# A change to a kernel

A Trainium2 kernel in raw Bass. Each change is traced through the code before it is run; then its result is given, and at the end why.

## The inputs

From the reference program:

~~~python
kernel_name = 'mk_dlrm_tower_d1_rec_r8_e1b013'
~~~

The reference program's inputs, by name, type and shape:

~~~text
r_dense_features: float32 [2048, 128]
ids: int32 [2048, 26]
tbl_0: float32 [125000, 128]
tbl_1: float32 [1000, 128]
tbl_2: float32 [12500, 128]
tbl_3: float32 [1250, 128]
tbl_4: float32 [1000, 128]
tbl_5: float32 [1000, 128]
tbl_6: float32 [12500, 128]
tbl_7: float32 [1250, 128]
tbl_8: float32 [1000, 128]
tbl_9: float32 [1250, 128]
tbl_10: float32 [1000, 128]
tbl_11: float32 [12500, 128]
tbl_12: float32 [12500, 128]
tbl_13: float32 [12500, 128]
tbl_14: float32 [1000, 128]
tbl_15: float32 [1000, 128]
tbl_16: float32 [12500, 128]
tbl_17: float32 [1000, 128]
tbl_18: float32 [12500, 128]
tbl_19: float32 [1000, 128]
tbl_20: float32 [1000, 128]
tbl_21: float32 [1250, 128]
tbl_22: float32 [1250, 128]
tbl_23: float32 [1250, 128]
tbl_24: float32 [12500, 128]
tbl_25: float32 [1250, 128]
W_top1: float32 [607, 512]
b_top1: float32 [512]
W_top2: float32 [512, 256]
b_top2: float32 [256]
W_top3: float32 [256, 1]
~~~

## The kernel

This version passes the check below.

~~~python
import concourse.bass as bass
from concourse import mybir
from contextlib import ExitStack
NUM_TABLES = 26
FEATURES = NUM_TABLES + 1
DIM = 128
P = 128
BATCH = 2048
CHUNK = 256
CHUNKS = BATCH // CHUNK
TILES_PER_CHUNK = CHUNK // P
HIDDEN1, HIDDEN2 = 512, 256
ROWS = [125000, 1000, 12500, 1250, 1000, 1000, 12500, 1250, 1000, 1250, 1000, 12500, 12500, 12500,
        1000, 1000, 12500, 1000, 12500, 1000, 1000, 1250, 1250, 1250, 12500, 1250]
PICKED = [1, 4, 5, 8, 10, 14]
GATHERED = [f for f in range(NUM_TABLES) if f not in PICKED]
PICK_ROWS = 1000
PICK_PARTS = 125
PICK_PER_PART = PICK_ROWS // PICK_PARTS
ONEHOTS = (len(PICKED) + 1) // 2
HALVES = [range(ONEHOTS), range(ONEHOTS, len(PICKED))]
AHEAD = 2
ORDER = [0] + [1 + f for f in GATHERED] + [1 + f for f in PICKED]
MOVED = 1 + len(GATHERED)
POSITIONS = 32
GROUP = 4
GROUPS = [list(range(a, min(a + GROUP, MOVED))) for a in range(0, MOVED, GROUP)]
BLOCKS = 4
SLOTS = 7
SECONDS = FEATURES - 1
QUADS = 8
GRAM_GROUPS = P // (BLOCKS * QUADS)
L1_BLOCKS, L2_BLOCKS = HIDDEN1 // P, HIDDEN2 // P
def slots_of(j):
    return min(SLOTS, SECONDS - SLOTS * j)
def build(nc, dense, ids, ids_rows, tables, w_pairs, w_dense, b1, w2, b2, w3, identity, row_ids, out):
    fp32, fp32r, i32 = mybir.dt.float32, mybir.dt.float32r, mybir.dt.int32
    ALU = mybir.AluOpType
    ACT = mybir.ActivationFunctionType
    N = len(PICKED)
    NG = len(GROUPS)
    assert NG % 2 == 0, "each bank of transposes serves every second group"
    HALF = NG // 2
    ctx = ExitStack()
    with ctx:
        def sb(name, shape, dt):
            return ctx.enter_context(nc.sbuf_tensor(name, shape, dt))
        def sem(name):
            return ctx.enter_context(nc.semaphore(name))
        idx = sb("idx", [P, 2, NUM_TABLES], i32)
        rows = sb("rows", [P, 2, MOVED, DIM], fp32)
        xt = sb("xt", [P, 2, P, POSITIONS], fp32)
        pairs = sb("pairs", [P, SLOTS, P], fp32)
        pairs_high = sb("pairs_high", [P, SLOTS, CHUNK], fp32r)
        pairs_low = sb("pairs_low", [P, SLOTS, CHUNK], fp32r)
        dense_high = sb("dense_high", [P, CHUNK], fp32r)
        dense_low = sb("dense_low", [P, CHUNK], fp32r)
        hidden = sb("hidden", [P, 4, CHUNK], fp32)
        h1, h2 = hidden[:, 0:2, :], hidden[:, 2:4, :]
        h1_high = sb("h1_high", [P, L1_BLOCKS, CHUNK], fp32r)
        h1_low = sb("h1_low", [P, L1_BLOCKS, CHUNK], fp32r)
        wp_high = sb("wp_high", [P, L1_BLOCKS, SLOTS, P], fp32r)
        wp_low = sb("wp_low", [P, L1_BLOCKS, SLOTS, P], fp32r)
        wd_high = sb("wd_high", [P, HIDDEN1], fp32r)
        wd_low = sb("wd_low", [P, HIDDEN1], fp32r)
        w2_high = sb("w2_high", [P, L1_BLOCKS, HIDDEN2], fp32r)
        w2_low = sb("w2_low", [P, L1_BLOCKS, HIDDEN2], fp32r)
        w3s = sb("w3s", [P, L2_BLOCKS], fp32)
        b1s = sb("b1s", [P, L1_BLOCKS], fp32)
        b2s = sb("b2s", [P, L2_BLOCKS], fp32)
        ident = sb("ident", [P, P], fp32)
        row_id = sb("row_id", [PICK_PARTS, PICK_PER_PART], fp32)
        tab_high = sb("tab_high", [PICK_PARTS, N, PICK_PER_PART, DIM], fp32r)
        tab_low = sb("tab_low", [PICK_PARTS, N, PICK_PER_PART, DIM], fp32r)
        ids32 = sb("ids32", [PICK_PARTS, N, CHUNK], i32)
        onehot = sb("onehot", [PICK_PARTS, ONEHOTS, PICK_PER_PART, CHUNK], fp32r)
        tab_raw = xt[0:PICK_PARTS, :, :, :].rearrange("p c s f -> p (c s f)").rearrange(
            "p (u n) -> p u n", n=PICK_PER_PART * DIM)
        w_raw = sb("w_raw", [P, L1_BLOCKS * HIDDEN2], fp32)
        y = w_raw[0:1, 0:CHUNK]
        raw = {"pairs": pairs[:].rearrange("p k s -> p (k s)"), "hidden": hidden[:].rearrange("p m s -> p (m s)"),
               "w_raw": w_raw[:]}
        BLOCK_HELD = ["pairs", "hidden", "w_raw", "hidden"]
        CUTS = [(BLOCK_HELD[m], w_pairs[m], SLOTS * P, wp_high[:, m, :, :].rearrange("p k n -> p (k n)"),
                 wp_low[:, m, :, :].rearrange("p k n -> p (k n)")) for m in range(L1_BLOCKS)]
        CUTS += [("w_raw", w_dense, 2 * HIDDEN1, wd_high[:], wd_low[:]),
                 ("hidden", w2, L1_BLOCKS * HIDDEN2, w2_high[:].rearrange("p k n -> p (k n)"),
                  w2_low[:].rearrange("p k n -> p (k n)"))]
        DENSE_CUT = L1_BLOCKS
        wd_sum = raw["w_raw"][:, 0:HIDDEN1]
        p_tr = ctx.enter_context(nc.psum_tensor("p_tr", [P, 2, GROUP, P], fp32))
        p_gram = ctx.enter_context(nc.psum_tensor("p_gram", [P, 2, QUADS, P], fp32))
        p_out = ctx.enter_context(nc.psum_tensor("p_out", [P, 2, 512], fp32))
        idx_loaded = [sem(f"idx_loaded{c}") for c in range(2)]
        dense_loaded = [sem(f"dense_loaded{c}") for c in range(2)]
        rows_free = sem("rows_free")
        gathered = [[sem(f"gathered{c}_{g}") for g in range(NG)] for c in range(2)]
        ids_loaded = [sem(f"ids_loaded{h}") for h in range(2)]
        ident_loaded = sem("ident_loaded")
        row_id_loaded = sem("row_id_loaded")
        tab_loaded = [sem(f"tab_loaded{u}") for u in range(N)]
        weights_loaded = sem("weights_loaded")
        raw_loaded = [sem(f"raw_loaded{n}") for n in range(len(CUTS))]
        w_highs = sem("w_highs")
        w_lows = sem("w_lows")
        wd_added = sem("wd_added")
        zeroed = sem("zeroed")
        tab_highs = sem("tab_highs")
        tab_lows = sem("tab_lows")
        onehot_ready = sem("onehot_ready")
        transposed = [sem(f"transposed{b}") for b in range(2)]
        tr_taken = [sem(f"tr_taken{b}") for b in range(2)]
        gram_ready = sem("gram_ready")
        gram_taken = {"act": sem("gram_taken_act"), "dve": sem("gram_taken_dve")}
        highs_cut = sem("highs_cut")
        lows_cut = sem("lows_cut")
        h1_highs = sem("h1_highs")
        h1_lows = sem("h1_lows")
        out_ready = [sem(f"out_ready{b}") for b in range(2)]
        out_taken = [sem(f"out_taken{b}") for b in range(2)]
        y_stored = sem("y_stored")
        def wait(eng, s, count):
            if not isinstance(count, int) or count > 0:
                eng.wait_ge(s, count)
        def tr_count(i, c, g):
            return (2 * i + c) * HALF + g // 2
        def gram_count(i, c, k):
            return (TILES_PER_CHUNK * i + c) * GRAM_GROUPS + k
        PICK_USES = [(N + 1) // 2, N // 2]
        L1_USES = L1_BLOCKS // 2
        LAYER_USES = [L1_USES + 1 + 1, L1_USES + 1]
        def out_count(i, b, stage, n=0):
            before = {"pick": 0, "l1": PICK_USES[b], "l2": PICK_USES[b] + L1_USES,
                      "l3": PICK_USES[b] + L1_USES + 1}[stage]
            steps = 0 if isinstance(i, int) and i == 0 else i * PICK_USES[b] + (i - 1) * LAYER_USES[b]
            if isinstance(i, int) and i == CHUNKS and stage != "pick":
                before -= PICK_USES[b]
            return steps + before + n
        block = ctx.enter_context(nc.Block())
        @block.sync
        def _(sp):
            def load_indices(i, c):
                if not (isinstance(i, int) and i == 0):
                    wait(sp, transposed[0], tr_count(i - 1, c, NG))
                    wait(sp, transposed[1], tr_count(i - 1, c, NG))
                sp.dma_start(idx[:, c, :], ids[bass.ds(i * CHUNK + c * P, P), :]).then_inc(idx_loaded[c], 16)
            def load_dense(i, c):
                sp.dma_start(rows[:, c, 0, :], dense[bass.ds(i * CHUNK + c * P, P), :]).then_inc(dense_loaded[c], 16)
            def load_tile(i, c):
                load_indices(i, c)
                load_dense(i, c)
            def load_ids(i, half):
                if not (isinstance(i, int) and i == 0):
                    wait(sp, onehot_ready, N * (i - 1) + HALVES[half][-1] + 1)
                for u in HALVES[half]:
                    sp.dma_start(ids32[:, u, :],
                                 ids_rows[PICKED[u]:PICKED[u] + 1, bass.ds(i * CHUNK, CHUNK)]
                                 .to_broadcast([PICK_PARTS, CHUNK])).then_inc(ids_loaded[half], 16)
            load_indices(0, 0)
            for u in range(N):
                sp.dma_start(tab_raw[:, u, :], tables[PICKED[u]].rearrange("(p k) d -> p (k d)", k=PICK_PER_PART)
                             ).then_inc(tab_loaded[u], 16)
                if u == 0:
                    sp.dma_start(row_id[:], row_ids).then_inc(row_id_loaded, 16)
                    load_ids(0, 0)
            load_ids(0, 1)
            load_dense(0, 0)
            sp.dma_start(ident[:], identity).then_inc(ident_loaded, 16)
            load_tile(0, 1)
            with sp.Fori(1, CHUNKS) as i:
                load_ids(i, 0)
                load_tile(i, 0)
                load_ids(i, 1)
                load_tile(i, 1)
        @block.gpsimd
        def _(pool):
            def gather_tile(i, c):
                wait(pool, idx_loaded[c], 16 * (i + 1))
                for g, group in enumerate(GROUPS):
                    if not (isinstance(i, int) and i == 0):
                        wait(pool, transposed[g % 2], tr_count(i - 1, c, g) + 1)
                        pool.sem_inc(rows_free, 1)
                    for pos in group:
                        if pos:
                            f = GATHERED[pos - 1]
                            pool.indirect_dma_start(
                                rows[:, c, pos, :], None, tables[f],
                                bass.IndirectOffsetOnAxis(idx[:, c, f:f + 1], 0)).then_inc(gathered[c][g], 16)
            for c in range(TILES_PER_CHUNK):
                gather_tile(0, c)
            with pool.Fori(1, CHUNKS) as i:
                for c in range(TILES_PER_CHUNK):
                    gather_tile(i, c)
        @block.tensor
        def _(pe):
            def claim(i, b, stage, n=0):
                wait(pe, out_taken[b], out_count(i, b, stage, n))
            def pick(i, picks):
                for u in picks:
                    claim(i, u % 2, "pick", u // 2)
                    wait(pe, onehot_ready, N * i + u + 1)
                    if isinstance(i, int) and i == 0:
                        wait(pe, tab_lows, u + 1)
                    for k in range(PICK_PER_PART):
                        for part in (tab_high, tab_low):
                            last = nc.tensor.matmul(p_out[:, u % 2, 0:CHUNK], part[:, u, k, :],
                                                    onehot[:, u % ONEHOTS, k, :],
                                                    start=(k == 0 and part is tab_high),
                                                    stop=(k == PICK_PER_PART - 1 and part is tab_low))
                    last.then_inc(out_ready[u % 2], 1)
            def transpose(i, c, groups):
                for g in groups:
                    group = GROUPS[g]
                    if g == 0:
                        wait(pe, dense_loaded[c], 16 * (i + 1))
                    n_dma = len([pos for pos in group if pos])
                    wait(pe, gathered[c][g], 16 * n_dma * (i + 1))
                    wait(pe, tr_taken[g % 2], tr_count(i, c, g))
                    for q, pos in enumerate(group):
                        last = nc.tensor.transpose(p_tr[:, g % 2, q, :], rows[:, c, pos, :], ident[:])
                    last.then_inc(transposed[g % 2], 1)
            def gram_tile(i, c):
                if c == 0:
                    for b in range(2):
                        wait(pe, out_taken[b], out_count(i, b, "l1"))
                for b in range(2):
                    wait(pe, tr_taken[b], tr_count(i, c, NG))
                x = xt[:, c, :, :].rearrange("p (k q s) f -> p k q s f", s=BLOCKS, q=QUADS)
                for k in range(GRAM_GROUPS):
                    for taken in gram_taken.values():
                        wait(pe, taken, gram_count(i, c, k - 1))
                    for q in range(QUADS):
                        last = nc.tensor.matmul(p_gram[:, k % 2, q, 0:BLOCKS * SECONDS], x[:, k, q, :, :].rearrange("p s f -> p (s f)"),
                                                x[:, k, q, :, 1:1 + SECONDS], start=True, stop=True)
                    last.then_inc(gram_ready, 1)
            def layer1(i, m):
                if m == 0:
                    wait(pe, highs_cut, 2 * TILES_PER_CHUNK * i)
                claim(i, m % 2, "l1", m // 2)
                cols = slice(m * P, (m + 1) * P)
                terms = [(wd_high[:, cols], wd_low[:, cols], dense_high[:], dense_low[:])]
                terms += [(wp_high[:, m, k, :], wp_low[:, m, k, :], pairs_high[:, k, :], pairs_low[:, k, :])
                          for k in range(SLOTS)]
                for k, (w_high, w_low, x_high, x_low) in enumerate(terms):
                    nc.tensor.matmul(p_out[:, m % 2, 0:CHUNK], w_high, x_high, start=(k == 0), stop=False)
                    nc.tensor.matmul(p_out[:, m % 2, 0:CHUNK], w_low, x_high, start=False, stop=False)
                if m == 0:
                    wait(pe, lows_cut, 2 * TILES_PER_CHUNK * i)
                for k, (w_high, w_low, x_high, x_low) in enumerate(terms):
                    last = nc.tensor.matmul(p_out[:, m % 2, 0:CHUNK], w_high, x_low, start=False,
                                            stop=(k == SLOTS))
                last.then_inc(out_ready[m % 2], 1)
            def layer2(i, m):
                if m == 0:
                    for b in range(2):
                        wait(pe, out_taken[b], out_count(i, b, "l2"))
                    wait(pe, h1_highs, L1_BLOCKS * i)
                cols = slice(m * P, (m + 1) * P)
                for k in range(L1_BLOCKS):
                    nc.tensor.matmul(p_out[:, m, 0:CHUNK], w2_high[:, k, cols], h1_high[:, k, :],
                                     start=(k == 0), stop=False)
                    nc.tensor.matmul(p_out[:, m, 0:CHUNK], w2_low[:, k, cols], h1_high[:, k, :],
                                     start=False, stop=False)
                if m == 0:
                    wait(pe, h1_lows, L1_BLOCKS * i)
                for k in range(L1_BLOCKS):
                    last = nc.tensor.matmul(p_out[:, m, 0:CHUNK], w2_high[:, k, cols], h1_low[:, k, :],
                                            start=False, stop=(k == L1_BLOCKS - 1))
                last.then_inc(out_ready[m], 1)
            def layer3(i):
                for b in range(2):
                    wait(pe, out_taken[b], out_count(i, b, "l3"))
                for k in range(L2_BLOCKS):
                    last = nc.tensor.matmul(p_out[0:1, 0, 0:CHUNK], w3s[:, k:k + 1], h2[:, k, :],
                                            start=(k == 0), stop=(k == L2_BLOCKS - 1))
                last.then_inc(out_ready[0], 1)
            thirds = [range(at, at + 2) for at in range(0, NG, 2)]
            def step(i, layers=True, last=False):
                pick(i, HALVES[0][AHEAD:])
                for n, groups in enumerate(thirds):
                    if isinstance(i, int) and n == 0:
                        wait(pe, ident_loaded, 16)
                    transpose(i, 0, groups)
                    pick(i, HALVES[1][n:n + 1])
                if layers:
                    for m in range(L1_BLOCKS):
                        layer1(i, m)
                else:
                    wait(pe, zeroed, 2)
                gram_tile(i, 0)
                for m, groups in enumerate(thirds):
                    transpose(i, 1, groups)
                    if layers and m < L2_BLOCKS:
                        layer2(i, m)
                if layers:
                    layer3(i)
                if not last:
                    pick(i + 1, HALVES[0][:AHEAD])
                gram_tile(i, 1)
            pick(0, HALVES[0][:AHEAD])
            step(0, layers=False)
            wait(pe, weights_loaded, 3 * 16)
            wait(pe, w_lows, len(CUTS))
            with pe.Fori(1, CHUNKS - 1) as i:
                step(i)
            step(CHUNKS - 1, last=True)
            for m in range(L1_BLOCKS):
                layer1(CHUNKS, m)
            for m in range(L2_BLOCKS):
                layer2(CHUNKS, m)
            layer3(CHUNKS)
        def copy_group(copy, c, g, done):
            group = GROUPS[g]
            src = p_tr[:, g % 2, 0:len(group), :].rearrange("p f s -> p s f")
            copy(xt[:, c, :, group[0]:group[-1] + 1], src).then_inc(done, 1)
        def copy_gram(copy, k, blocks, done):
            x = pairs[:].rearrange("p g (k q s) -> p g k s q", s=BLOCKS, q=QUADS)
            for s in blocks:
                for j in range(BLOCKS):
                    n = slots_of(j)
                    at = s * SECONDS + SLOTS * j
                    last = copy(x[32 * j:32 * j + 32, 0:n, k, s, :],
                                p_gram[32 * s:32 * s + 32, k % 2, :, at:at + n].rearrange("p q g -> p g q"))
            last.then_inc(done, 1)
        @block.scalar
        def _(act):
            copy = nc.scalar.copy
            def load_raw(n):
                held, dram, width, _, _ = CUTS[n]
                before = [m for m in range(n) if CUTS[m][0] == held]
                if before:
                    act.wait_ge(w_lows, before[-1] + 1)
                act.dma_start(raw[held][:, 0:width], dram).then_inc(raw_loaded[n], 16)
            for u in range(N):
                act.wait_ge(tab_loaded[u], 16)
                copy(tab_high[:, u, :, :].rearrange("p k d -> p (k d)"), tab_raw[:, u, :]).then_inc(tab_highs, 1)
            for n in range(3):
                load_raw(n)
            for to, of in ((b1s, b1), (b2s, b2), (w3s, w3)):
                act.dma_start(to[:], of).then_inc(weights_loaded, 16)
            def cut_weights(cuts):
                for n in cuts:
                    held, _, width, high, _ = CUTS[n]
                    if n == DENSE_CUT:
                        act.wait_ge(wd_added, 1)
                        copy(high, wd_sum).then_inc(w_highs, 1)
                    else:
                        act.wait_ge(raw_loaded[n], 16)
                        copy(high, raw[held][:, 0:width]).then_inc(w_highs, 1)
            def take_picked(i, picks):
                for u in picks:
                    b = u % 2
                    act.wait_ge(out_ready[b], out_count(i, b, "pick", u // 2 + 1))
                    copy(xt[:, :, :, MOVED + u],
                         p_out[:, b, 0:CHUNK].rearrange("p (c s) -> p c s", c=2)).then_inc(out_taken[b], 1)
            def take_transposes(i, c, groups):
                for g in groups:
                    act.wait_ge(transposed[1], tr_count(i, c, g) + 1)
                    copy_group(copy, c, g, tr_taken[1])
            def take_gram(i, c):
                wait(act, lows_cut, 2 * (TILES_PER_CHUNK * i + c))
                for k in range(GRAM_GROUPS):
                    act.wait_ge(gram_ready, gram_count(i, c, k + 1))
                    copy_gram(copy, k, (0, 1), gram_taken["act"])
            def cut_highs(i, c):
                at = slice(c * P, (c + 1) * P)
                act.wait_ge(tr_taken[0], tr_count(i, c, 0) + 1)
                copy(dense_high[:, at], xt[:, c, :, 0]).then_inc(highs_cut, 1)
                for taken in gram_taken.values():
                    act.wait_ge(taken, gram_count(i, c, GRAM_GROUPS))
                copy(pairs_high[:, :, at], pairs[:]).then_inc(highs_cut, 1)
            def take_layer1(i, blocks=range(L1_BLOCKS)):
                for m in blocks:
                    act.wait_ge(out_ready[m % 2], out_count(i, m % 2, "l1", m // 2 + 1))
                    if m >= 2:
                        act.wait_ge(h1_lows, L1_BLOCKS * (i - 1) + m - 1)
                    nc.scalar.activation(h1[:, m % 2, :], p_out[:, m % 2, 0:CHUNK], ACT.Relu,
                                         bias=b1s[:, m:m + 1]).then_inc(out_taken[m % 2], 1)
                    act.wait_ge(out_taken[m % 2], out_count(i, m % 2, "l1", m // 2 + 1))
                    copy(h1_high[:, m, :], h1[:, m % 2, :]).then_inc(h1_highs, 1)
            def take_layer2(i, blocks=range(L2_BLOCKS)):
                for m in blocks:
                    act.wait_ge(out_ready[m], out_count(i, m, "l2", 1))
                    nc.scalar.activation(h2[:, m, :], p_out[:, m, 0:CHUNK], ACT.Relu,
                                         bias=b2s[:, m:m + 1]).then_inc(out_taken[m], 1)
            def take_layer3(i):
                act.wait_ge(out_ready[0], out_count(i, 0, "l3", 1))
                copy(y, p_out[0:1, 0, 0:CHUNK]).then_inc(out_taken[0], 1)
                act.wait_ge(out_taken[0], out_count(i, 0, "l3", 1))
                act.dma_start(out[:, bass.ds((i - 1) * CHUNK, CHUNK)], y).then_inc(y_stored, 16)
            def step(i, layers=True, last=False):
                take_picked(i, HALVES[0][AHEAD:])
                for n in range(HALF):
                    take_transposes(i, 0, [2 * n + 1])
                    take_picked(i, HALVES[1][n:n + 1])
                if layers:
                    take_layer1(i)
                else:
                    cut_weights(range(0, 3))
                    load_raw(3)
                    load_raw(4)
                take_gram(i, 0)
                cut_highs(i, 0)
                if not layers:
                    cut_weights(range(3, 5))
                    load_raw(5)
                for n in range(HALF):
                    take_transposes(i, 1, [2 * n + 1])
                    if layers and n < L2_BLOCKS:
                        take_layer2(i, [n])
                if layers:
                    take_layer3(i)
                take_gram(i, 1)
                if not last:
                    take_picked(i + 1, HALVES[0][:AHEAD])
                cut_highs(i, 1)
                if layers:
                    act.wait_ge(y_stored, 16 * i)
                else:
                    cut_weights([5])
            act.wait_ge(tab_lows, N)
            take_picked(0, HALVES[0][:AHEAD])
            step(0, layers=False)
            act.wait_ge(weights_loaded, 3 * 16)
            with act.Fori(1, CHUNKS - 1) as i:
                step(i)
            step(CHUNKS - 1, last=True)
            take_layer1(CHUNKS)
            take_layer2(CHUNKS)
            take_layer3(CHUNKS)
            act.wait_ge(y_stored, 16 * CHUNKS)
        @block.vector
        def _(dve):
            copy = nc.vector.tensor_copy
            def make_onehots(i, half, tables):
                dve.wait_ge(ids_loaded[half], 16 * len(HALVES[half]) * (i + 1))
                for u in tables:
                    if not (isinstance(i, int) and i == 0 and half == 0):
                        chunk, before = (i, u - ONEHOTS) if half else (i - 1, u + ONEHOTS if u + ONEHOTS < N else u)
                        dve.wait_ge(out_ready[before % 2], out_count(chunk, before % 2, "pick", before // 2 + 1))
                    for k in range(PICK_PER_PART):
                        last = nc.vector.tensor_scalar(onehot[:, u % ONEHOTS, k, :], ids32[:, u, :],
                                                       row_id[:, k:k + 1], None, ALU.is_equal)
                    last.then_inc(onehot_ready, 1)
            def cut_lows(i, c):
                at = slice(c * P, (c + 1) * P)
                dve.wait_ge(highs_cut, 2 * (TILES_PER_CHUNK * i + c) + 1)
                nc.vector.tensor_tensor(dense_low[:, at], xt[:, c, :, 0], dense_high[:, at].bitcast(fp32),
                                        ALU.subtract).then_inc(lows_cut, 1)
                dve.wait_ge(highs_cut, 2 * (TILES_PER_CHUNK * i + c) + 2)
                nc.vector.tensor_tensor(pairs_low[:, :, at], pairs[:], pairs_high[:, :, at].bitcast(fp32),
                                        ALU.subtract).then_inc(lows_cut, 1)
            def take_transposes(i, c, groups=range(0, NG, 2)):
                for g in groups:
                    dve.wait_ge(transposed[0], tr_count(i, c, g) + 1)
                    copy_group(copy, c, g, tr_taken[0])
            def take_gram(i, c, groups=range(GRAM_GROUPS)):
                if 0 in groups:
                    wait(dve, highs_cut, 2 * (TILES_PER_CHUNK * i + c))
                for k in groups:
                    dve.wait_ge(gram_ready, gram_count(i, c, k + 1))
                    copy_gram(copy, k, (2, 3), gram_taken["dve"])
            def cut_h1(i, m):
                dve.wait_ge(h1_highs, L1_BLOCKS * (i - 1) + m + 1)
                nc.vector.tensor_tensor(h1_low[:, m, :], h1[:, m % 2, :], h1_high[:, m, :].bitcast(fp32),
                                        ALU.subtract).then_inc(h1_lows, 1)
            def step(i, first=False, last=False):
                make_onehots(i, 1, HALVES[1][:1])
                if not first:
                    cut_lows(i - 1, 1)
                for n in range(HALF):
                    take_transposes(i, 0, [2 * n])
                    if HALVES[1][n + 1:n + 2]:
                        make_onehots(i, 1, HALVES[1][n + 1:n + 2])
                if first:
                    make_onehots(1, 0, [0])
                    cut_weights(range(0, 3))
                    dve.wait_ge(w_lows, 1)
                    nc.vector.memset(pairs[:, slots_of(BLOCKS - 1):, :], 0.0).then_inc(zeroed, 1)
                else:
                    for m in range(L1_BLOCKS):
                        if not last and m < ONEHOTS:
                            make_onehots(i + 1, 0, [m])
                        cut_h1(i, m)
                take_gram(i, 0, range(GRAM_GROUPS - 1))
                if first:
                    make_onehots(1, 0, [1])
                take_gram(i, 0, [GRAM_GROUPS - 1])
                if not first:
                    dve.wait_ge(out_ready[1], out_count(i, 1, "l1", L1_USES))
                cut_lows(i, 0)
                if first:
                    cut_weights(range(3, 5))
                take_transposes(i, 1)
                if first:
                    make_onehots(1, 0, HALVES[0][2:])
                take_gram(i, 1)
                if first:
                    cut_weights([5])
            def cut_table(u):
                dve.wait_ge(tab_highs, u + 1)
                nc.vector.tensor_tensor(tab_low[:, u, :, :].rearrange("p k d -> p (k d)"), tab_raw[:, u, :],
                                        tab_high[:, u, :, :].rearrange("p k d -> p (k d)").bitcast(fp32),
                                        ALU.subtract).then_inc(tab_lows, 1)
            def cut_weights(cuts):
                for n in cuts:
                    held, _, width, high, low = CUTS[n]
                    whole = raw[held][:, 0:width]
                    if n == DENSE_CUT:
                        dve.wait_ge(raw_loaded[n], 16)
                        nc.vector.tensor_tensor(wd_sum, whole[:, 0:HIDDEN1], whole[:, HIDDEN1:], ALU.add
                                                ).then_inc(wd_added, 1)
                        whole = wd_sum
                    dve.wait_ge(w_highs, n + 1)
                    nc.vector.tensor_tensor(low, whole, high.bitcast(fp32), ALU.subtract).then_inc(w_lows, 1)
            for u in range(2):
                cut_table(u)
            dve.wait_ge(row_id_loaded, 16)
            make_onehots(0, 0, [0])
            for u in range(2, N):
                cut_table(u)
            make_onehots(0, 0, range(1, ONEHOTS))
            dve.wait_ge(tab_lows, N)
            nc.vector.memset(xt[:, :, :, FEATURES:], 0.0).then_inc(zeroed, 1)
            step(0, first=True)
            with dve.Fori(1, CHUNKS - 1) as i:
                step(i)
            step(CHUNKS - 1, last=True)
            cut_lows(CHUNKS - 1, 1)
            for m in range(L1_BLOCKS):
                cut_h1(CHUNKS, m)
def kernel(**inputs):
    import numpy as np
    import concourse.bacc as bacc
    from concourse import mybir as _mybir
    from concourse.bass_utils import run_bass_kernel_spmd
    nc = bacc.Bacc("TRN2", target_bir_lowering=False, num_devices=1)
    arrays = {}
    def give(name, a):
        a = np.ascontiguousarray(a)
        arrays[name] = a
        return nc.dram_tensor(name, a.shape, _mybir.dt.from_np(a.dtype), kind="ExternalInput").ap()
    ids = np.asarray(inputs["ids"])
    w1 = np.asarray(inputs["W_top1"])
    n_pairs = FEATURES * (FEATURES - 1) // 2
    w_pairs = np.zeros((BLOCKS, 32, SLOTS, HIDDEN1), w1.dtype)
    for b in range(1, FEATURES):
        j, slot = (b - 1) // SLOTS, (b - 1) % SLOTS
        for a in range(b):
            f, g = sorted((ORDER[a], ORDER[b]))
            w_pairs[j, a, slot] = w1[DIM + f * FEATURES - f * (f + 1) // 2 + g - f - 1]
    w_dense = np.stack([w1[:DIM], w1[DIM + n_pairs:]], axis=1)
    out = nc.dram_tensor("y_out", (BATCH, 1), _mybir.dt.from_np(w1.dtype), kind="ExternalOutput").ap()
    build(
        nc,
        dense=give("dense", inputs["r_dense_features"]),
        ids=give("ids", ids),
        ids_rows=give("ids_rows", ids.T),
        tables=[give(f"tbl_{f}", inputs[f"tbl_{f}"]) for f in range(NUM_TABLES)],
        w_pairs=give("w_pairs", w_pairs.reshape(P, SLOTS, L1_BLOCKS, P).transpose(2, 0, 1, 3).reshape(
            L1_BLOCKS, P, SLOTS * P)),
        w_dense=give("w_dense", w_dense.reshape(P, 2 * HIDDEN1)),
        b1=give("b1", np.asarray(inputs["b_top1"]).reshape(L1_BLOCKS, P).T),
        w2=give("w2", np.asarray(inputs["W_top2"]).reshape(L1_BLOCKS, P, HIDDEN2).transpose(1, 0, 2)
                .reshape(P, L1_BLOCKS * HIDDEN2)),
        b2=give("b2", np.asarray(inputs["b_top2"]).reshape(L2_BLOCKS, P).T),
        w3=give("w3", np.asarray(inputs["W_top3"]).reshape(L2_BLOCKS, P).T),
        identity=give("identity", np.eye(P, dtype=np.float32)),
        row_ids=give("row_ids", np.arange(PICK_ROWS, dtype=np.float32).reshape(PICK_PARTS, PICK_PER_PART)),
        out=out.rearrange("b o -> o b"),
    )
    r = run_bass_kernel_spmd(nc, [arrays], core_ids=[0])
    return r.results[0]["y_out"]
~~~

## The check

Each version is built for the chip and then run in the instruction-level simulator with its race detector on. The run must end, and the outputs must be finite and agree with the reference within bounds. A version can fail by a data race, a semaphore race, a deadlock, NaN or inf, wrong values, a read of memory that it has not written, or a refusal by the build. The simulator fills memory that was never written with NaN and refuses most reads of bytes that still belong to an earlier tile. The race detector takes semaphore waits and drains, with what follows from them, as order. Queue order serves between TensorE's matmuls and transposes, except in the row-tile case below; on another engine it does not order a compute instruction's write after an earlier compute instruction's read, whatever the distance. It also counts as data races, when nothing orders them, two engines on one PSUM bank and 32-partition quadrant, reads included; two matmuls from different row tiles of one tiling mode into one bank and quadrant; and two Pool instructions in which different Q7 cores both read or both write the same 16 partitions, the cores being counted from each operand's start partition. A wait on an engine's compute instruction covers its earlier compute instructions. Most reads of SBUF or PSUM bytes last written under another tensor's name are refused, padding included.

## Change 1, to the kernel above

~~~diff
--- before.py
+++ after.py
@@ -19,7 +19,8 @@
 PICK_PER_PART = PICK_ROWS // PICK_PARTS
 ONEHOTS = (len(PICKED) + 1) // 2
 HALVES = [range(ONEHOTS), range(ONEHOTS, len(PICKED))]
-AHEAD = 2
+PICKED_AHEAD = [1, 0]
+PICKED_AFTER = [[2, 3], [4], [5]]
 ORDER = [0] + [1 + f for f in GATHERED] + [1 + f for f in PICKED]
 MOVED = 1 + len(GATHERED)
 POSITIONS = 32
@@ -47,7 +48,7 @@
             return ctx.enter_context(nc.sbuf_tensor(name, shape, dt))
         def sem(name):
             return ctx.enter_context(nc.semaphore(name))
-        idx = sb("idx", [P, 2, NUM_TABLES], i32)
+        idx = sb("idx", [P, 2, 2, NUM_TABLES], i32)
         rows = sb("rows", [P, 2, MOVED, DIM], fp32)
         xt = sb("xt", [P, 2, P, POSITIONS], fp32)
         pairs = sb("pairs", [P, SLOTS, P], fp32)
@@ -91,7 +92,7 @@
         p_tr = ctx.enter_context(nc.psum_tensor("p_tr", [P, 2, GROUP, P], fp32))
         p_gram = ctx.enter_context(nc.psum_tensor("p_gram", [P, 2, QUADS, P], fp32))
         p_out = ctx.enter_context(nc.psum_tensor("p_out", [P, 2, 512], fp32))
-        idx_loaded = [sem(f"idx_loaded{c}") for c in range(2)]
+        idx_loaded = [[sem(f"idx_loaded{e}_{c}") for c in range(2)] for e in range(2)]
         dense_loaded = [sem(f"dense_loaded{c}") for c in range(2)]
         rows_free = sem("rows_free")
         gathered = [[sem(f"gathered{c}_{g}") for g in range(NG)] for c in range(2)]
@@ -139,16 +140,19 @@
         block = ctx.enter_context(nc.Block())
         @block.sync
         def _(sp):
-            def load_indices(i, c):
+            def load_indices(j, e, c):
+                if not (isinstance(j, int) and j == 0):
+                    wait(sp, transposed[0], tr_count(2 * (j - 1) + e, c, NG))
+                    wait(sp, transposed[1], tr_count(2 * (j - 1) + e, c, NG))
+                sp.dma_start(idx[:, e, c, :], ids[bass.ds((2 * j + e) * CHUNK + c * P, P), :]
+                             ).then_inc(idx_loaded[e][c], 16)
+            def load_dense(i, c):
                 if not (isinstance(i, int) and i == 0):
-                    wait(sp, transposed[0], tr_count(i - 1, c, NG))
-                    wait(sp, transposed[1], tr_count(i - 1, c, NG))
-                sp.dma_start(idx[:, c, :], ids[bass.ds(i * CHUNK + c * P, P), :]).then_inc(idx_loaded[c], 16)
-            def load_dense(i, c):
+                    wait(sp, transposed[0], tr_count(i - 1, c, 0) + 1)
                 sp.dma_start(rows[:, c, 0, :], dense[bass.ds(i * CHUNK + c * P, P), :]).then_inc(dense_loaded[c], 16)
-            def load_tile(i, c):
-                load_indices(i, c)
-                load_dense(i, c)
+            def load_tile(j, e, c):
+                load_indices(j, e, c)
+                load_dense(2 * j + e, c)
             def load_ids(i, half):
                 if not (isinstance(i, int) and i == 0):
                     wait(sp, onehot_ready, N * (i - 1) + HALVES[half][-1] + 1)
@@ -156,7 +160,7 @@
                     sp.dma_start(ids32[:, u, :],
                                  ids_rows[PICKED[u]:PICKED[u] + 1, bass.ds(i * CHUNK, CHUNK)]
                                  .to_broadcast([PICK_PARTS, CHUNK])).then_inc(ids_loaded[half], 16)
-            load_indices(0, 0)
+            load_indices(0, 0, 0)
             for u in range(N):
                 sp.dma_start(tab_raw[:, u, :], tables[PICKED[u]].rearrange("(p k) d -> p (k d)", k=PICK_PER_PART)
                              ).then_inc(tab_loaded[u], 16)
@@ -166,16 +170,20 @@
             load_ids(0, 1)
             load_dense(0, 0)
             sp.dma_start(ident[:], identity).then_inc(ident_loaded, 16)
-            load_tile(0, 1)
-            with sp.Fori(1, CHUNKS) as i:
-                load_ids(i, 0)
-                load_tile(i, 0)
-                load_ids(i, 1)
-                load_tile(i, 1)
+            load_tile(0, 0, 1)
+            def load_chunk(j, e):
+                for c in range(TILES_PER_CHUNK):
+                    load_ids(2 * j + e, c)
+                    load_tile(j, e, c)
+            load_chunk(0, 1)
+            with sp.Fori(1, CHUNKS // 2) as j:
+                for e in range(2):
+                    load_chunk(j, e)
         @block.gpsimd
         def _(pool):
-            def gather_tile(i, c):
-                wait(pool, idx_loaded[c], 16 * (i + 1))
+            def gather_tile(j, e, c):
+                i = 2 * j + e
+                wait(pool, idx_loaded[e][c], 16 * (j + 1))
                 for g, group in enumerate(GROUPS):
                     if not (isinstance(i, int) and i == 0):
                         wait(pool, transposed[g % 2], tr_count(i - 1, c, g) + 1)
@@ -185,12 +193,15 @@
                             f = GATHERED[pos - 1]
                             pool.indirect_dma_start(
                                 rows[:, c, pos, :], None, tables[f],
-                                bass.IndirectOffsetOnAxis(idx[:, c, f:f + 1], 0)).then_inc(gathered[c][g], 16)
-            for c in range(TILES_PER_CHUNK):
-                gather_tile(0, c)
-            with pool.Fori(1, CHUNKS) as i:
+                                bass.IndirectOffsetOnAxis(idx[:, e, c, f:f + 1], 0)).then_inc(gathered[c][g], 16)
+            def gather_chunk(j, e):
                 for c in range(TILES_PER_CHUNK):
-                    gather_tile(i, c)
+                    gather_tile(j, e, c)
+            for e in range(2):
+                gather_chunk(0, e)
+            with pool.Fori(1, CHUNKS // 2) as j:
+                for e in range(2):
+                    gather_chunk(j, e)
         @block.tensor
         def _(pe):
             def claim(i, b, stage, n=0):
@@ -276,28 +287,29 @@
                 last.then_inc(out_ready[0], 1)
             thirds = [range(at, at + 2) for at in range(0, NG, 2)]
             def step(i, layers=True, last=False):
-                pick(i, HALVES[0][AHEAD:])
                 for n, groups in enumerate(thirds):
-                    if isinstance(i, int) and n == 0:
+                    if isinstance(i, int) and i == 0 and n == 0:
                         wait(pe, ident_loaded, 16)
                     transpose(i, 0, groups)
-                    pick(i, HALVES[1][n:n + 1])
+                    pick(i, PICKED_AFTER[n])
                 if layers:
                     for m in range(L1_BLOCKS):
                         layer1(i, m)
                 else:
                     wait(pe, zeroed, 2)
                 gram_tile(i, 0)
+                if not layers:
+                    pick(i + 1, PICKED_AHEAD)
                 for m, groups in enumerate(thirds):
                     transpose(i, 1, groups)
                     if layers and m < L2_BLOCKS:
                         layer2(i, m)
                 if layers:
                     layer3(i)
-                if not last:
-                    pick(i + 1, HALVES[0][:AHEAD])
+                    if not last:
+                        pick(i + 1, PICKED_AHEAD)
                 gram_tile(i, 1)
-            pick(0, HALVES[0][:AHEAD])
+            pick(0, sorted(PICKED_AHEAD))
             step(0, layers=False)
             wait(pe, weights_loaded, 3 * 16)
             wait(pe, w_lows, len(CUTS))
@@ -355,8 +367,8 @@
                          p_out[:, b, 0:CHUNK].rearrange("p (c s) -> p c s", c=2)).then_inc(out_taken[b], 1)
             def take_transposes(i, c, groups):
                 for g in groups:
-                    act.wait_ge(transposed[1], tr_count(i, c, g) + 1)
-                    copy_group(copy, c, g, tr_taken[1])
+                    act.wait_ge(transposed[g % 2], tr_count(i, c, g) + 1)
+                    copy_group(copy, c, g, tr_taken[g % 2])
             def take_gram(i, c):
                 wait(act, lows_cut, 2 * (TILES_PER_CHUNK * i + c))
                 for k in range(GRAM_GROUPS):
@@ -389,37 +401,37 @@
                 act.wait_ge(out_taken[0], out_count(i, 0, "l3", 1))
                 act.dma_start(out[:, bass.ds((i - 1) * CHUNK, CHUNK)], y).then_inc(y_stored, 16)
             def step(i, layers=True, last=False):
-                take_picked(i, HALVES[0][AHEAD:])
                 for n in range(HALF):
-                    take_transposes(i, 0, [2 * n + 1])
-                    take_picked(i, HALVES[1][n:n + 1])
+                    take_transposes(i, 0, [2 * n + 1] if layers else [2 * n, 2 * n + 1])
+                    take_picked(i, PICKED_AFTER[n])
                 if layers:
                     take_layer1(i)
                 else:
                     cut_weights(range(0, 3))
-                    load_raw(3)
-                    load_raw(4)
                 take_gram(i, 0)
                 cut_highs(i, 0)
                 if not layers:
-                    cut_weights(range(3, 5))
-                    load_raw(5)
+                    load_raw(3)
+                    load_raw(4)
                 for n in range(HALF):
-                    take_transposes(i, 1, [2 * n + 1])
+                    take_transposes(i, 1, [2 * n + 1] if layers else [2 * n, 2 * n + 1])
                     if layers and n < L2_BLOCKS:
                         take_layer2(i, [n])
                 if layers:
                     take_layer3(i)
+                else:
+                    cut_weights(range(3, 5))
+                    load_raw(5)
                 take_gram(i, 1)
                 if not last:
-                    take_picked(i + 1, HALVES[0][:AHEAD])
+                    take_picked(i + 1, PICKED_AHEAD)
                 cut_highs(i, 1)
                 if layers:
                     act.wait_ge(y_stored, 16 * i)
                 else:
                     cut_weights([5])
             act.wait_ge(tab_lows, N)
-            take_picked(0, HALVES[0][:AHEAD])
+            take_picked(0, sorted(PICKED_AHEAD))
             step(0, layers=False)
             act.wait_ge(weights_loaded, 3 * 16)
             with act.Fori(1, CHUNKS - 1) as i:
@@ -464,39 +476,44 @@
                 dve.wait_ge(h1_highs, L1_BLOCKS * (i - 1) + m + 1)
                 nc.vector.tensor_tensor(h1_low[:, m, :], h1[:, m % 2, :], h1_high[:, m, :].bitcast(fp32),
                                         ALU.subtract).then_inc(h1_lows, 1)
-            def step(i, first=False, last=False):
-                make_onehots(i, 1, HALVES[1][:1])
-                if not first:
-                    cut_lows(i - 1, 1)
-                for n in range(HALF):
-                    take_transposes(i, 0, [2 * n])
-                    if HALVES[1][n + 1:n + 2]:
-                        make_onehots(i, 1, HALVES[1][n + 1:n + 2])
-                if first:
-                    make_onehots(1, 0, [0])
-                    cut_weights(range(0, 3))
-                    dve.wait_ge(w_lows, 1)
-                    nc.vector.memset(pairs[:, slots_of(BLOCKS - 1):, :], 0.0).then_inc(zeroed, 1)
-                else:
-                    for m in range(L1_BLOCKS):
-                        if not last and m < ONEHOTS:
-                            make_onehots(i + 1, 0, [m])
-                        cut_h1(i, m)
-                take_gram(i, 0, range(GRAM_GROUPS - 1))
-                if first:
-                    make_onehots(1, 0, [1])
-                take_gram(i, 0, [GRAM_GROUPS - 1])
-                if not first:
-                    dve.wait_ge(out_ready[1], out_count(i, 1, "l1", L1_USES))
+            def first_step():
+                for u in HALVES[1]:
+                    make_onehots(0, 1, [u])
+                cut_weights([0])
+                dve.wait_ge(w_lows, 1)
+                nc.vector.memset(pairs[:, slots_of(BLOCKS - 1):, :], 0.0).then_inc(zeroed, 1)
+                make_onehots(1, 0, [0])
+                take_gram(0, 0, [0])
+                cut_weights(range(1, 3))
+                take_gram(0, 0, [1])
+                make_onehots(1, 0, [1])
+                take_gram(0, 0, range(2, GRAM_GROUPS))
+                cut_lows(0, 0)
+                cut_weights(range(3, 5))
+                for k in range(GRAM_GROUPS):
+                    take_gram(0, 1, [k])
+                    if k == 1:
+                        make_onehots(1, 0, [2])
+                make_onehots(1, 1, HALVES[1][:1])
+                cut_weights([5])
+                make_onehots(1, 1, HALVES[1][1:2])
+            def step(i, last=False):
+                take_transposes(i, 0, [0])
+                make_onehots(i, 1, HALVES[1][2:])
+                take_transposes(i, 0, range(2, NG, 2))
+                cut_lows(i - 1, 1)
+                for m in range(L1_BLOCKS):
+                    if not last and m < ONEHOTS:
+                        make_onehots(i + 1, 0, [m])
+                    cut_h1(i, m)
+                take_gram(i, 0)
+                take_transposes(i, 1, [0])
+                dve.wait_ge(out_ready[1], out_count(i, 1, "l1", L1_USES))
                 cut_lows(i, 0)
-                if first:
-                    cut_weights(range(3, 5))
-                take_transposes(i, 1)
-                if first:
-                    make_onehots(1, 0, HALVES[0][2:])
+                take_transposes(i, 1, range(2, NG, 2))
+                if not last:
+                    make_onehots(i + 1, 1, HALVES[1][:2])
                 take_gram(i, 1)
-                if first:
-                    cut_weights([5])
             def cut_table(u):
                 dve.wait_ge(tab_highs, u + 1)
                 nc.vector.tensor_tensor(tab_low[:, u, :, :].rearrange("p k d -> p (k d)"), tab_raw[:, u, :],
@@ -522,7 +539,7 @@
             make_onehots(0, 0, range(1, ONEHOTS))
             dve.wait_ge(tab_lows, N)
             nc.vector.memset(xt[:, :, :, FEATURES:], 0.0).then_inc(zeroed, 1)
-            step(0, first=True)
+            first_step()
             with dve.Fori(1, CHUNKS - 1) as i:
                 step(i)
             step(CHUNKS - 1, last=True)
~~~

### Trace

1. Hunks in order.
 - `AHEAD` becomes `PICKED_AHEAD = [1, 0]` and `PICKED_AFTER = [[2, 3], [4], [5]]`.
 - `idx` gains a parity axis, and `idx_loaded` becomes four semaphores.
 - SP: `load_indices` is keyed on (j, e), `load_dense` has its own wait on `transposed[0]`, and chunk 1 is peeled.
 - Pool: the same parity scheme.
 - PE: pick 2 moves after transposes 0 and 1, and picks 1, 0 of chunk 1 come before the tile 1 transposes.
 - ACT: takes both `p_tr` banks in chunk 0; the weight loads and cuts move.
 - DVE: `first_step` takes no transposes; `step` is reordered.

2. Space. Bytes per partition: idx 416, rows 21504, xt 32768, pairs 3584, pairs_high/low 14336, dense_high/low 2048, hidden 4096, h1_high/low 8192, wp 28672, wd 4096, w2 8192, small tensors 576, tab 49152, ids32 6144, onehot 24576, w_raw 4096. The sum is 212448, against about 212800 (roughly 208 KiB). Rounding the three tiny tensors to 32 bytes adds 64, giving 212512. It fits with about 300 bytes left, though narrowly. PSUM stays at 2 + 4 + 2 banks.

3. Can an index load overwrite indices still in use? Chunk 2 (j=1, e=0), tile 0 waits for both `transposed` banks at `tr_count(0, 0, 6)` = 3. PE waited for every `gathered[0][g]` before those transposes, so the reads of `idx[:, 0, 0]` are over. Pool waits `idx_loaded[0][0]` >= 32, and only one load per semaphore is in flight. Chunk 7 is j=3, e=1; `Fori(1, 4)` covers chunks 2 to 7. Closed.

4. `load_dense(i, c)` lost the stronger wait. It now waits `transposed[0]` >= `tr_count(i-1, c, 0) + 1`, which for i=1, c=0 is 1. Position 0 is in group 0, whose last transpose makes that increment, so row 0 has been read. PE had already waited for `dense_loaded[c]`, so the two loads cannot mix counts.

5. One-hot order. DVE makes 0; 1, 2; 3, 4, 5 of chunk 0, then 0, 1, 2, 3, 4 of chunk 1, and 5 inside `step(1)`. Later chunks follow the same order, so `onehot_ready >= N*i+u+1` names the right one. Slot reuse: u=3 waits for pick 0, u=4 for pick 1, u=5 for pick 2; next-chunk 0, 1, 2 wait for picks 3, 4, 5. Bank 0 still sees 0, 2, 4 and bank 1 sees 1, 3, 5, so picking 1 before 0 leaves each bank's count intact. Claim(1, bank 1) needs `out_taken[1]` 3: picks 1, 3, 5, all taken.

6. Can chunk 0 lock up? PE transposes 0, 1, and ACT takes both. Picks 2, 3 need one-hots 3 and 4 in all; DVE gets one-hot 3 after pick 0 and one-hot 5 after pick 2. ACT takes 4, 5, cuts highs 0 to 2, then enters gram. DVE cuts low 0, zeroes `pairs`, makes one-hot (1,0) after pick 3, takes gram 0, cuts lows 1 and 2 (highs already done), takes gram 1, makes one-hot (1,1), and takes gram 2 and 3. PE then picks 1, 0 of chunk 1. SP's `load_ids(1, 0)` needs only `onehot_ready` 3. No cycle appears.

7. Second half of chunk 0. ACT's `load_raw(3)` waits `w_lows` 2 and `load_raw(4)` waits 3, both met before DVE's gram 1. ACT takes six transposes and cuts high 3; DVE cuts low 3, adds `wd_sum`; ACT copies high 4; DVE cuts low 4. `load_raw(5)` waits `w_lows` 4. One-hot (1,3) needs pick (1,0), already issued. Cut 5 follows on both engines. PE's `w_lows` 6 is reached.

8. DVE in `first_step` reads `pairs` in `cut_lows(0, 0)` and then writes `pairs` in `take_gram(0, 1, [0])`. Queue order on DVE does not order a write after a read. Formerly DVE's own `tr_taken[0]` increments carried this through PE, but ACT now makes them. Is anything left? PE's `gram_taken` wait for k=0 is 3, before the cut, and the one-hots are earlier too. However, between the two lies cut 4: `wd_added` is incremented by a DVE instruction after the cut, ACT does `act.wait_ge(wd_added, 1)` before its copy, and DVE does `dve.wait_ge(w_highs, 5)`. That round trip covers the read. ACT's own write waits `lows_cut` 2.

9. In `step(i)` the same pair is `cut_lows(i, 0)` and `take_gram(i, 1)`. DVE takes groups 2 and 4 after the cut, PE's gram waits `tr_taken[0]` at `tr_count(i, 1, 6)`, and `gram_ready` returns it to DVE. For tile 0, PE's `layer1` waits `lows_cut` 4i after `cut_lows(i-1, 1)`, before its gram.

10. `tr_taken[0]` is incremented by two engines. ACT makes 1 to 6 in chunk 0. PE's transpose (1, 0, 0) waits for 6 and DVE's first increment follows `transposed[0]` >= 7, so the increments cannot mix. The same chain orders ACT's PSUM bank 0 reads before DVE's.

11. `xt` position 0. DVE writes tile 0 in step i after `cut_lows(i-1, 0)`. For i=1, PE's gram (0, 1) waited for DVE `gram_taken` up to 6, incremented after that cut; for i≥2, groups 2 and 4 carry it. `take_transposes(i, 1, [0])`, now before the `out_ready[1]` wait, writes tile 1; its readers in `cut_lows(i-1, 1)` and `cut_highs(i-1, 1)` are covered by PE's `lows_cut` wait. ACT's dense read waits `tr_taken[0]`. Picked columns of chunk i+1 are written after `take_gram(i, c=1)`, so PE is done with both tiles.

12. `dense_low` and `pairs_low` are overwritten for tile 0 only after `out_ready[1]` at the last layer 1 use. `y` and `h1` reuse raw buffers, but PE waited `w_lows` 6 before layer 1. The `pairs` zeroing is ordered before ACT's gram writes through `zeroed` 2.

13. Steady `step`: DVE takes group 0, and one-hot 5 waits for pick 2, which PE issues after groups 0 and 1. Late in the step, one-hots 3, 4 of i+1 wait for picks 0, 1 of i+1 after `layer3`; PE needs DVE's tile 1 groups and one-hots 0, 1, done earlier. SP's `load_ids(i+1, 1)` waits `N*i+6` and `load_dense` for group 0 of chunk i; both are past. In the last step the `not last` guards agree on all engines.

14. No fault was found. The riskiest new access is DVE's write of `pairs` in `take_gram(0, 1, [0])`, closed by `act.wait_ge(wd_added, 1)` together with `dve.wait_ge(w_highs, n + 1)`. The remaining risks are the thin SBUF margin and an overlooked same-engine hazard. The forecast is a pass.

Verdict before the run: it passes the check (chance of passing: 86 in 100).

### Result

The version passed the check.

## Why change 1 passed

A near version deadlocked:

~~~text
DeadlockException: Deadlock detected!
simulate(): machine quiescent with 17 timeline(s) still parked — deadlock:
  core 0 I-1073: parked on SemWait { wait: SyncWait { sync_type: semaphore, id: 148, ant_name: Some("gram_taken_act"), wait_mode: sem_ge_imm, wait_value: Some(1), wait_reg: None }, receive_overhead_ns: 12 }
  core 0 I-2259: parked on SemWait { wait: SyncWait { sync_type: semaphore, id: 137, ant_name: Some("w_lows"), wait_mode: sem_ge_imm, wait_value: Some(2), wait_reg: None }, receive_overhead_ns: 4 }
[cut]
~~~

From that version to this one:

~~~diff
--- before.py
+++ after.py
@@ -409,11 +409,9 @@
                 else:
                     cut_weights(range(0, 3))
-                    load_raw(3)
-                    load_raw(4)
                 take_gram(i, 0)
                 cut_highs(i, 0)
                 if not layers:
-                    cut_weights(range(3, 5))
-                    load_raw(5)
+                    load_raw(3)
+                    load_raw(4)
                 for n in range(HALF):
                     take_transposes(i, 1, [2 * n + 1] if layers else [2 * n, 2 * n + 1])
@@ -422,4 +420,7 @@
                 if layers:
                     take_layer3(i)
+                else:
+                    cut_weights(range(3, 5))
+                    load_raw(5)
                 take_gram(i, 1)
                 if not last:
@@ -484,8 +485,10 @@
                 make_onehots(1, 0, [0])
                 take_gram(0, 0, [0])
+                cut_weights(range(1, 3))
+                take_gram(0, 0, [1])
                 make_onehots(1, 0, [1])
-                take_gram(0, 0, range(1, GRAM_GROUPS))
+                take_gram(0, 0, range(2, GRAM_GROUPS))
                 cut_lows(0, 0)
-                cut_weights(range(1, 5))
+                cut_weights(range(3, 5))
                 for k in range(GRAM_GROUPS):
                     take_gram(0, 1, [k])
~~~

The easiest place to break is the weight staging around the first gram in chunk 0. `load_raw(3)` reuses `hidden`, so `act.wait_ge(w_lows, before[-1] + 1)` asks for 2, that is, DVE's cut 1.

In the near version ACT issued that wait before `take_gram(i, 0)`, while DVE reached cut 1 only after all four gram groups. PE's group 2 waits for `gram_taken_act` 1, DVE's third group waits for `gram_ready` 3, and ACT had taken no group. This is a closed cycle. The message shows two of its waits: `gram_taken_act` at 1 (likely PE) and `w_lows` at 2 (likely ACT). DVE's wait is in the part not shown.

In the passing version ACT runs `take_gram(i, 0)` and `cut_highs(i, 0)` before `load_raw(3)`, and DVE runs `cut_weights(range(1, 3))` after group 0, which needs only `gram_ready` 1. By the code either move alone opens this cycle; neither alone was run. The rule comes from the code: each engine meets its waits in program order, and `p_gram` has only two halves.

The second risk is DVE rewriting `pairs` at tile 1 after `cut_lows(0, 0)`. The `wd_added` and `w_highs` 5 round trip through ACT orders it.

On a chip. No chip run of this version is shown, and a pass in the simulator leaves that open.

The trace in hindsight. The forecast was right. Step 6 decided it: it walks chunk 0 with cuts 1 and 2 after gram group 0 and finds no cycle. Step 7 adds that `load_raw(3)` and `load_raw(4)` need `w_lows` 2 and 3, both met before gram group 1. Step 8 closes the same-engine hazard on `pairs` that appeared when DVE lost its chunk 0 transposes. The SBUF sum of 212448 bytes, 212512 with rounding, recounts correctly against about 212800. The pass settles both doubts left in step 14 for the checker: the kernel fits, and no same-engine hazard was reported. No step rested on left-out lines.

To carry over. When buffer-reuse waits or staging work move around a double-buffered exchange among three engines, list each engine's waits in program order for the first chunk. Check that no engine needs a later step of a peer that itself needs this engine's next release.
